# A change to a kernel

A Trainium2 kernel in raw Bass. Each change is traced through the code before it is run; then its result is given, and at the end why.

## The inputs

The reference program's inputs, by name, type and shape:

~~~text
L0_attn_x: float32 [4, 512, 128]
L0_attn_w_qkv: float32 [384, 128]
L0_attn_w_o: float32 [128, 128]
L0_ffn_Wqkv: float32 [6, 128, 3072]
L0_ffn_q_scale: float32 [6, 64]
L0_ffn_k_scale: float32 [6, 64]
L0_ffn_Wo: float32 [6, 1024, 128]
L0_ffn_ln_g: float32 [6, 128]
L0_ffn_ln_b: float32 [6, 128]
L0_ffn_W1: float32 [6, 128, 682]
L0_ffn_b1: float32 [6, 682]
L0_ffn_W2: float32 [6, 341, 128]
L0_ffn_b2: float32 [6, 128]
~~~

## The kernel

This version passes the check below. Parts that the changes do not touch are left out, as marked.

~~~python
from contextlib import ExitStack
import concourse.bass as bass
import numpy as np
from concourse import mybir
F32 = mybir.dt.float32
BF16 = mybir.dt.bfloat16
F32R = mybir.dt.float32r
ALU = mybir.AluOpType
ACT = mybir.ActivationFunctionType
AX_X = mybir.AxisListType.X
P = 128
SEQS, SEQ = 4, 512
TPS = SEQ // P
DEPTH = 6
PASSES = 2
HEADS, DH = 16, 64
INNER = HEADS * DH
HALF = INNER // 2
UH = HEADS // 2
PAIRS = UH // 2
WIN = 32
WPT = P // WIN
KEYS = 2 * WIN
HID = int(P * 4 * 2 / 3)
CHUNKS = [(c, min(P, HID - c)) for c in range(0, HID, P)]
NCH = len(CHUNKS)
UPS = 2 * TPS
UPL = UPS * SEQS
UPP = UPL * DEPTH
QK_SCALE = 8.0
DV = DH + 1
NORM_LIMIT = 1e12
EPS = 1e-5
MASKED = -1e30
ONE, DMA_ONE = 1, 16
BLOCKS = 6
HS = SEQ // 2
MEAN_AT, VAR_AT, SPREAD_AT, GATED_AT, DOWN_AT = 3, 4, 5, 6, 7
TAIL = UPS
def rotary_base():
    half = np.arange(0, DH, 2, dtype=np.float32)
    inv_freq = (1.0 / np.float32(10000.0) ** (half / np.float32(DH))).astype(np.float32)
    t = np.arange(SEQ, dtype=np.float32)
    freqs = t[:, None] * inv_freq[None, :]
    freqs = np.concatenate([freqs, freqs], -1)
    base = (half + 0.4 * DH) / (1.4 * DH)
    power = (t - SEQ // 2) / (WIN // 2)
    scale = base[None, :].astype(np.float64) ** power[:, None]
    scale = np.concatenate([scale, scale], -1)
    cos, sin = np.cos(freqs.astype(np.float64)), np.sin(freqs.astype(np.float64))
    sign = np.where(np.arange(DH) < DH // 2, 1.0, -1.0)
    out = np.empty((2, 2, SEQ, DH))
    for qk, s in enumerate((scale, 1.0 / scale)):
        out[0, qk] = cos * s
        out[1, qk] = sin * s * sign
    out = out.reshape(2, 2, TPS, P, DH).transpose(3, 2, 0, 1, 4)
    return np.ascontiguousarray(out.astype(np.float32))
def score_mask():
    ws, hp, q, first, g, key = np.meshgrid(
        np.arange(2), np.arange(2), np.arange(WIN), np.arange(2), np.arange(2), np.arange(KEYS), indexing="ij")
    prev = key < WIN
    seen = np.where(prev, key >= q, key - WIN <= q)
    seen &= ~((first == 0) & (g == 0) & (ws == 0) & prev)
    return np.where(seen, 0.0, MASKED).reshape(P, 2, 2 * KEYS)
def build(nc, x, w_qkv, w_o, Wqkv, Wo, W1, W2, scales_dram, vecs_dram, rot_dram, mask_dram, ident_dram, out):
    ctx = ExitStack()
    with ctx:
        def sb(name, shape, dt=F32):
            return ctx.enter_context(nc.sbuf_tensor(name, shape, dt))
        def sem(name):
            return ctx.enter_context(nc.semaphore(name))
# ... lines 72 to 75 left out
        minus_half = sb("minus_half", [P, UH * 2])
# ... lines 77 to 92 left out
        xs_hi = [sb(f"xs_hi{i}", [P, SEQ], F32R) for i in range(2)]
        xs_lo = [sb(f"xs_lo{i}", [P, SEQ], F32R) for i in range(2)]
        sq = sb("sq", [P, 2 * UH, DH])
        sq_half = sb("sq_half", [P, 2 * UH, DH // 2])
        rotated = sb("rotated", [P, 4, 2, UH, DH])
        rot_c = [rotated[:, h, :, :, :] for h in range(2)]
        rot_s = [rotated[:, 2 + h, :, :, :] for h in range(2)]
        xtok = rotated[:, 0:2, :, :, :].rearrange("p i a h d -> p (i a h d)").rearrange("p (n d) -> p n d", d=P)
        mac_fd = [rotated[:, s, 0, :, :].rearrange("p h d -> p (h d)") for s in range(SEQS)]
        mac_sq = [rotated[:, s, 1, :, :].rearrange("p h d -> p (h d)") for s in range(SEQS)]
        ss = [sb(f"ss{h}", [P, 2 * UH]) for h in range(2)]
        rn = [sb(f"rn{h}", [P, 2 * UH]) for h in range(2)]
        qt = [sb(f"qt{h}", [P, PAIRS, P]) for h in range(2)]
        kt = [sb(f"kt{h}", [P, PAIRS, WIN + SEQ]) for h in range(2)]
        vn = [sb(f"vn{h}", [P, UH, DV]) for h in range(2)]
# ... lines 108 to 120 left out
        var = sb("var", [P, TPS])
        rstd = sb("rstd", [P, TPS])
# ... lines 123 to 132 left out
        tr0, tr1, s_ps, f_ps = (ctx.enter_context(nc.psum_tensor(n, [P, 512], F32)) for n in ("tr0", "tr1", "s_ps", "f_ps"))
        o_ps = ctx.enter_context(nc.psum_tensor("o_ps", [P, 2, 512], F32))
        qk_ps = ctx.enter_context(nc.psum_tensor("qk_ps", [P, 2, 512], F32))
        wide = [tr0, tr1, f_ps, s_ps]
        gated_banks = [tr0, tr1, f_ps]
        consts_in = sem("consts_in")
        consts_ready = sem("consts_ready")
        zeros_ready = sem("zeros_ready")
# ... lines 141 to 152 left out
        w1_split = sem("w1_split")
        xs_in = sem("xs_in")
        xs_hi_ready = sem("xs_hi_ready")
        xs_split = sem("xs_split")
        qk_ready = sem("qk_ready")
        v_ready = sem("v_ready")
        sq_ready = sem("sq_ready")
        halved = sem("halved")
        ss_ready = sem("ss_ready")
        rot_parts = sem("rot_parts")
        rot_added = sem("rot_added")
        rn_ready = sem("rn_ready")
        qkn_ready = sem("qkn_ready")
# ... lines 166 to 170 left out
        max_ready = sem("max_ready")
        dif_ready = sem("dif_ready")
# ... lines 173 to 180 left out
        rden_ready = sem("rden_ready")
        on_ready = sem("on_ready")
        otp_ready = sem("otp_ready")
        ot_ready = sem("ot_ready")
        y_ready = sem("y_ready")
        y_added = sem("y_added")
# ... lines 187 to 191 left out
        fvar_ready = sem("fvar_ready")
        frstd_ready = sem("frstd_ready")
        frb_ready = sem("frb_ready")
        fn_ready = sem("fn_ready")
        fn_hi_ready = sem("fn_hi_ready")
        fn_split = sem("fn_split")
        gated_ps = sem("gated_ps")
        gate_ready = sem("gate_ready")
        hid_ready = sem("hid_ready")
# ... lines 201 to 219 left out
        def slots(p):
            return range(p * UPP - 2, (p + 1) * UPP + TAIL)
        def live(p, u):
            return p * UPP <= u < (p + 1) * UPP
        def ffn_of(p, n, at):
            it = n // UPS - 1
            return it if n % UPS == at and p * SEQS * DEPTH <= it < (p + 1) * SEQS * DEPTH else None
        def staged_for(p, n, at):
            it = n // UPS + 1
            return it if live(p, n) and n % UPS == at and it < (p + 1) * SEQS * DEPTH else None
        def layer_slot(p, n):
            return (n // UPL, n % UPL) if live(p, n) else (0, -1)
        def layers_done(p, it):
            return max(0, it - SEQS * (p * DEPTH) - SEQS + 1) + p * SEQS * DEPTH
# ... lines 234 to 245 left out
            def load_wo(g):
                sp.wait_ge(y_ready, ONE + UPL * max(0, g - 1))
                sp.dma_start(wo[g % 2][:, :, :, :, :].rearrange("p c g b n -> p (c g b n)"), Wo[g % DEPTH, :, :]).then_inc(wo_in, 16)
            def load_w1(g):
                sp.wait_ge(w1_split, ONE + g)
                sp.dma_start(w1[:, :], W1[g % DEPTH, :, :]).then_inc(w1_in, 16)
# ... lines 252 to 313 left out
            sp.wait_ge(out_done, 16)
        @block.gpsimd
        def _(pool):
            for released in (halved, rn_ready, rot_added, w1_split, frstd_ready):
                pool.sem_inc(released, ONE)
            for h in range(2):
                nc.gpsimd.memset(vtail[h][:, :, :], 0.0).then_inc(zeros_ready, 1)
                nc.gpsimd.memset(kt[h][:, :, :], 0.0).then_inc(zeros_ready, 1)
                nc.gpsimd.memset(vn[h][:, :, DH:DV], 1.0).then_inc(zeros_ready, 1)
            nc.gpsimd.memset(mean_mat[:, :], 1.0 / P).then_inc(zeros_ready, 1)
            nc.gpsimd.memset(minus_half[:, :], -0.5).then_inc(zeros_ready, 1)
            nc.gpsimd.memset(xs[:, 0:1], 0.0).then_inc(zeros_ready, 1)
            nc.gpsimd.memset(fs[:, 0:1], 0.0).then_inc(zeros_ready, 1)
            pool.wait_ge(zeros_ready, 10)
            def split_low(g, b):
                k = g * BLOCKS + b
# ... lines 330 to 333 left out
            def split_w1(g):
                pool.wait_ge(w1_hi_ready, g + 1)
                nc.gpsimd.tensor_tensor(w1_lo[:, :], w1[:, :], w1_hi[:, :], ALU.subtract).then_inc(w1_split, 1)
            def rotary_tables(g, t):
                pool.wait_ge(rot_parts, ONE + UPL * max(0, g - 1))
                pool.wait_ge(vecs_in, 32)
                pool.wait_ge(consts_in, 48)
                nc.gpsimd.tensor_tensor(rot[g % 2][:, t, :, :, :].rearrange("p c a d -> p c (a d)"),
                                        rot_base[:, t, :, :, :].rearrange("p c a d -> p c (a d)"),
                                        scales[:, g % DEPTH, :, :].rearrange("p a d -> p (a d)").unsqueeze(1).to_broadcast([P, 2, 2 * DH]),
                                        ALU.mult).then_inc(rot_ready, 1)
            def half_squares(U):
                pool.wait_ge(sq_ready, ONE + U + 1)
                pool.wait_ge(ss_ready, ONE + U)
                nc.gpsimd.tensor_tensor(sq_half[:, :, :], sq[:, :, 0:DH // 2], sq[:, :, DH // 2:DH], ALU.add).then_inc(halved, 1)
            def add_rotated(U):
                pool.wait_ge(rot_parts, ONE + U + 1)
                h = U % 2
                nc.gpsimd.tensor_tensor(rot_c[h], rot_c[h], rot_s[h], ALU.add).then_inc(rot_added, 1)
            def inverse_norms(U):
                pool.wait_ge(ss_ready, ONE + U + 1)
                pool.wait_ge(qkn_ready, ONE + max(0, U - 1))
                h = U % 2
                nc.gpsimd.tensor_tensor(rn[h][:, :], ss[h][:, :], minus_half[:, :], ALU.pow).then_inc(rn_ready, 1)
            def macaron_std(n):
                s = n % SEQS
                pool.wait_ge(mvar_ready, n + 1)
                nc.gpsimd.tensor_tensor(mac_rstd[:, s, :], mac_var[:, s, :], minus_half[:, 0:TPS], ALU.pow).then_inc(mrstd_ready, 1)
            for t in range(TPS):
                rotary_tables(0, t)
            for b in range(BLOCKS):
                split_low(0, b)
            for p in range(PASSES):
                for s in range(SEQS):
                    macaron_std(2 * p * SEQS + s)
                for n in slots(p):
                    if live(p, n + 2):
                        half_squares(n + 2)
                    g, m = layer_slot(p, n)
                    if m == 9:
                        split_w1(g)
# ... lines 375 to 378 left out
                            rotary_tables(g + 1, (m - 13) // 4)
                    if live(p, n + 2):
                        add_rotated(n + 2)
                        inverse_norms(n + 2)
                    if (it := ffn_of(p, n, VAR_AT)) is not None:
                        pool.wait_ge(fvar_ready, ONE + it + 1)
                        nc.gpsimd.tensor_tensor(rstd[:, :], var[:, :], minus_half[:, 0:TPS], ALU.pow).then_inc(frstd_ready, 1)
                if p == 0:
                    for s in range(SEQS):
                        macaron_std(SEQS + s)
        @block.scalar
        def _(act):
            for released in (sq_ready, qt_ready, kt_ready, prob_ready, pt_ready, vn_ready, ot_ready, fd_ready, fsq_ready,
                             fn_hi_ready, gate_ready):
                act.sem_inc(released, ONE)
            act.wait_ge(consts_in, 48)
            nc.scalar.activation(ident16[:, :], ident[:, :], ACT.Copy).then_inc(consts_ready, 1)
# ... lines 396 to 398 left out
            def macaron_squares(n):
                s = n % SEQS
                act.wait_ge(mcen_ready, n + 1)
                nc.scalar.activation(mac_sq[s], wide[s][:, :], ACT.Square).then_inc(msq_ready, 1)
                nc.scalar.activation(mac_fd[s], wide[s][:, :], ACT.Copy).then_inc(mfd_ready, 1)
            def split_high(g, b):
                k = g * BLOCKS + b
                act.wait_ge(block_in[k % 2], 16 * (k // 2 + 1))
                act.wait_ge(v_ready, ONE + UPL * max(0, g - 1))
                nc.scalar.activation(wqkv_hi[g % 2][:, b * HALF:(b + 1) * HALF], staging[k % 2][:, :], ACT.Copy
                                     ).then_inc(wqkv_hi_ready, 1)
            def split_w1_high(g):
                act.wait_ge(w1_in, 16 * g + 16)
                act.wait_ge(gated_ps, ONE + 2 * NCH * SEQS * g)
                nc.scalar.activation(w1_hi[:, :], w1[:, :], ACT.Copy).then_inc(w1_hi_ready, 1)
            def tokens_high(it):
                act.wait_ge(xs_in, 32 * it + 32)
                act.wait_ge(v_ready, ONE + UPS * max(0, it - 1))
                nc.scalar.activation(xs_hi[it % 2][:, :], xs[:, :], ACT.Copy).then_inc(xs_hi_ready, 1)
            def squares(U):
                act.wait_ge(qk_ready, ONE + U + 1)
                act.wait_ge(halved, ONE + U)
                nc.scalar.activation(sq[:, :, :].rearrange("p a d -> p (a d)"), qk_ps[:, :, :].rearrange("p a n -> p (a n)"),
                                     ACT.Square).then_inc(sq_ready, 1)
            def queries(U):
                act.wait_ge(qtp_ready, ONE + U + 1)
                act.wait_ge(s_ready, ONE + max(0, U - 1))
                nc.scalar.activation(qt[U % 2][:, :, :].rearrange("p a n -> p (a n)"), tr0[:, :], ACT.Copy).then_inc(qt_ready, 1)
            def keys(U):
                act.wait_ge(ktp_ready, ONE + U + 1)
                at = WIN + U // 2 % TPS * P
                nc.scalar.activation(kt[U % 2][:, :, at:at + P], tr1[:, :].rearrange("p (a n) -> p a n", a=PAIRS),
                                     ACT.Copy).then_inc(kt_ready, 1)
            def exps(U):
                act.wait_ge(dif_ready, ONE + U + 1)
                nc.scalar.activation(prob[U % 2][:, :, :], prob[U % 2][:, :, :], ACT.Exp, scale=QK_SCALE).then_inc(prob_ready, 1)
            def values(U):
                TG, h = U // 2, U % 2
                act.wait_ge(v_ready, ONE + U + 1)
                act.wait_ge(vs_in[h], TG * 16 + DMA_ONE)
                act.wait_ge(vtail_in[h], TG * 16 + DMA_ONE)
                act.wait_ge(o_ready, ONE + max(0, U - 1))
                nc.scalar.activation(vn[h][:, :, 0:DH], tr0[:, :].rearrange("p (h d) -> p h d", d=DH), ACT.Copy).then_inc(vn_ready, 1)
            def weights_out(U):
                act.wait_ge(ptp_ready, ONE + U + 1)
                act.wait_ge(o_ready, ONE + max(0, U - 1))
                nc.scalar.activation(pt[U % 2][:, :, :].rearrange("p a n -> p (a n)"), tr1[:, :], ACT.Copy).then_inc(pt_ready, 1)
            def outputs(U):
                act.wait_ge(otp_ready, ONE + U + 1)
                act.wait_ge(y_ready, ONE + max(0, U - 1))
                nc.scalar.activation(ot[U % 2][:, :, :, :, :, :].rearrange("p a b c d q -> p (a b c d q)"), tr0[:, :],
                                     ACT.Copy).then_inc(ot_ready, 1)
            def centred(it):
                act.wait_ge(fcen_ready, ONE + it + 1)
                nc.scalar.activation(fsq[:, :], f_ps[:, :], ACT.Square).then_inc(fsq_ready, 1)
                nc.scalar.activation(fd[:, :], f_ps[:, :], ACT.Copy).then_inc(fd_ready, 1)
            def normed_high(it):
                l = it // SEQS % DEPTH
                act.wait_ge(fn_ready, ONE + it + 1)
                act.wait_ge(gated_ps, ONE + 2 * NCH * it)
                nc.scalar.activation(fn_hi[:, :], fd[:, :], ACT.Identity, bias=vecs[:, l, 1:2]).then_inc(fn_hi_ready, 1)
            def gates(it):
                l = it // SEQS % DEPTH
                for i in range(2 * NCH):
                    j, (_, m) = i // 2, CHUNKS[i // 2]
                    k = 2 * NCH * it + i
                    act.wait_ge(gated_ps, ONE + k + 1)
                    act.wait_ge(hid_ready, ONE + max(0, k - 2))
                    nc.scalar.activation(gate[i % 3][0:m, :], gated_banks[i % 3][0:m, HS:SEQ], ACT.Gelu,
                                         bias=vecs[0:m, l, 3 + NCH + j:4 + NCH + j]).then_inc(gate_ready, 1)
            for b in range(BLOCKS):
                split_high(0, b)
            act.wait_ge(vecs_in, 32)
            for p in range(PASSES):
                for s in range(SEQS):
                    macaron_squares(2 * p * SEQS + s)
                act.wait_ge(zeros_ready, 10)
                tokens_high(p * SEQS * DEPTH)
                for n in slots(p):
                    if live(p, n):
                        queries(n)
                        keys(n)
                    if live(p, n - 1):
                        exps(n - 1)
                    if live(p, n + 2):
                        squares(n + 2)
                    if live(p, n):
                        values(n)
                    if live(p, n - 1):
                        weights_out(n - 1)
                    g, m = layer_slot(p, n)
                    if g + 1 < PASSES * DEPTH and m >= 0 and m % 4 == 2 and m // 4 < BLOCKS:
                        split_high(g + 1, m // 4)
                    if m == 8:
                        split_w1_high(g)
                    if live(p, n - 2):
                        outputs(n - 2)
                    if (it := staged_for(p, n, 1)) is not None:
                        tokens_high(it)
                    if (it := ffn_of(p, n, MEAN_AT)) is not None:
                        centred(it)
                    if (it := ffn_of(p, n, SPREAD_AT)) is not None:
                        normed_high(it)
                    if (it := ffn_of(p, n, GATED_AT)) is not None:
                        gates(it)
                if p == 0:
                    for s in range(SEQS):
                        macaron_squares(SEQS + s)
                    act.wait_ge(tw_ready, 1)
                    nc.scalar.activation(wvT[:, :], tr0[:, 0:P], ACT.Copy)
                    nc.scalar.activation(woT[:, :], tr0[:, P:2 * P], ACT.Copy).then_inc(tw_out, 1)
                    act.wait_ge(vsum_ps, 1)
                    nc.scalar.activation(vsum[:, :], tr1[:, 0:SEQS], ACT.Copy).then_inc(vsum_ready, 1)
# ... lines 512 to 514 left out
                                     ACT.Copy).then_inc(tokens_ready, 1)
        @block.vector
        def _(dve):
            for released in (ss_ready, rot_parts, qkn_ready, max_ready, dif_ready, rden_ready, on_ready, y_added, xs_split,
                             fvar_ready, fn_ready, fn_split, hid_ready, xa_ready):
                dve.sem_inc(released, ONE)
            dve.wait_ge(consts_in, 48)
            dve.wait_ge(zeros_ready, 10)
            nc.vector.tensor_tensor(centre_mat[:, :], ident[:, :], mean_mat[:, :], ALU.subtract).then_inc(consts_ready, 1)
            dve.wait_ge(vecs_in, 32)
            def macaron_variance(n):
# ... lines 526 to 532 left out
            def macaron_ln(n0):
                for s in range(SEQS):
                    macaron_variance(n0 + s)
                for s in range(SEQS):
                    macaron_out(n0 + s)
            def tokens_low(it):
                dve.wait_ge(xs_hi_ready, it + 1)
                nc.vector.tensor_tensor(xs_lo[it % 2][:, :], xs[:, :], xs_hi[it % 2][:, :].bitcast(F32), ALU.subtract
                                        ).then_inc(xs_split, 1)
            def rotate(U):
                h, t, g = U % 2, U // 2 % TPS, U // UPL
                dve.wait_ge(sq_ready, ONE + U + 1)
                dve.wait_ge(ktp_ready, ONE + max(0, U - 1))
                if U % UPL == 0:
                    dve.wait_ge(rot_ready, TPS * (g + 1))
                src = qk_ps[:, :, :].rearrange("p a (h d) -> p a h d", d=DH)
                def part(sin, lo, n):
                    return rot[g % 2][:, t, sin, :, lo:lo + n].unsqueeze(2).to_broadcast([P, 2, UH, n])
                nc.vector.tensor_tensor(rot_c[h], src, part(0, 0, DH), ALU.mult)
                H2 = DH // 2
                dve.wait_ge(rot_added, ONE + max(0, U - 1))
                for lo in (0, H2):
                    to = H2 - lo
                    last = nc.vector.tensor_tensor(rot_s[h][:, :, :, to:to + H2], src[:, :, :, lo:lo + H2], part(1, lo, H2), ALU.mult)
                last.then_inc(rot_parts, 1)
            def square_sums(U):
                dve.wait_ge(halved, ONE + U + 1)
                dve.wait_ge(rn_ready, ONE + max(0, U - 1))
                nc.vector.tensor_reduce(ss[U % 2][:, :], sq_half[:, :, :], AX_X, ALU.add).then_inc(ss_ready, 1)
            def normalise(U):
                h = U % 2
                dve.wait_ge(rot_added, ONE + U + 1)
                dve.wait_ge(rn_ready, ONE + U + 1)
                folded = rot_c[h].rearrange("p a h d -> p (a h) d")
                nc.vector.scalar_tensor_tensor(folded, rn[h][:, :].unsqueeze(2).to_broadcast([P, 2 * UH, DH]), NORM_LIMIT,
                                               folded, ALU.min, ALU.mult).then_inc(qkn_ready, 1)
            def row_maxima(U):
                dve.wait_ge(s_ready, ONE + U + 1)
                nc.vector.tensor_reduce(row_max[U % 2][:, :], s_ps[:, :].rearrange("p (a k) -> p a k", k=KEYS), AX_X, ALU.max
                                        ).then_inc(max_ready, 1)
            def differences(U):
                dve.wait_ge(max_ready, ONE + U + 1)
                dve.wait_ge(ptp_ready, ONE + max(0, U - 1))
                nc.vector.tensor_tensor(prob[U % 2][:, :, :], s_ps[:, :].rearrange("p (a k) -> p a k", k=KEYS),
                                        row_max[U % 2][:, :].unsqueeze(2).to_broadcast([P, 2 * PAIRS, KEYS]), ALU.subtract
                                        ).then_inc(dif_ready, 1)
            def weighed():
                return o_ps[:, :, 0:PAIRS * DV].rearrange("p g (a d) -> p g a d", d=DV)
            def output_norm(U):
                dve.wait_ge(o_ready, ONE + U + 1)
                nc.vector.reciprocal(rden[:, :, :].unsqueeze(3), weighed()[:, :, :, DH:DV]).then_inc(rden_ready, 1)
                dve.wait_ge(rden_ready, ONE + U + 1)
                dve.wait_ge(otp_ready, ONE + max(0, U - 1))
                nc.vector.tensor_tensor(on[U % 2][:, :, :, :], weighed()[:, :, :, 0:DH],
                                        rden[:, :, :].unsqueeze(3).to_broadcast([P, 2, PAIRS, DH]), ALU.mult).then_inc(on_ready, 1)
            def add_output(U):
                dve.wait_ge(y_ready, ONE + U + 1)
                dve.wait_ge(y_added, ONE + U)
                s, t = U // UPS % SEQS, U // 2 % TPS
                cols = xa[:, s, t * P:(t + 1) * P]
                nc.vector.tensor_tensor(cols, tr1[:, 0:P], cols, ALU.add).then_inc(y_added, 1)
            def variance(it):
                dve.wait_ge(fvarp_ready, ONE + it + 1)
                nc.vector.tensor_scalar(var[:, :], f_ps[:, 0:TPS], EPS, None, ALU.add).then_inc(fvar_ready, 1)
            def spread(it):
                l = it // SEQS % DEPTH
                dve.wait_ge(frb_ready, ONE + it + 1)
                nc.vector.scalar_tensor_tensor(fd[:, :], fd[:, :], vecs[:, l, 0:1], f_ps[:, :], ALU.mult, ALU.mult).then_inc(fn_ready, 1)
            def normed_low(it):
                l = it // SEQS % DEPTH
                dve.wait_ge(fn_hi_ready, ONE + it + 1)
                nc.vector.scalar_tensor_tensor(fn_lo[:, :], fd[:, :], vecs[:, l, 1:2], fn_hi[:, :].bitcast(F32), ALU.add, ALU.subtract
                                               ).then_inc(fn_split, 1)
            def hidden(it):
                l = it // SEQS % DEPTH
                for i in range(2 * NCH):
                    j, (_, m) = i // 2, CHUNKS[i // 2]
                    half = slice((i % 2) * HS, (i % 2 + 1) * HS)
                    dve.wait_ge(gate_ready, ONE + 2 * NCH * it + i + 1)
                    nc.vector.scalar_tensor_tensor(hid[j][0:m, half], gated_banks[i % 3][0:m, 0:HS], vecs[0:m, l, 3 + j:4 + j],
                                                   gate[i % 3][0:m, :], ALU.add, ALU.mult).then_inc(hid_ready, 1)
            def add_ffn(it):
                l, s = it // SEQS % DEPTH, it % SEQS
                dve.wait_ge(fy_ready, ONE + it + 1)
                nc.vector.scalar_tensor_tensor(xa[:, s, :], f_ps[:, :], vecs[:, l, 2:3], xa[:, s, :], ALU.add, ALU.add).then_inc(xa_ready, 1)
            for p in range(PASSES):
                if p == 0:
                    dve.wait_ge(x0_ready, SEQS)
                macaron_ln(2 * p * SEQS)
                tokens_low(p * SEQS * DEPTH)
                for n in slots(p):
                    if live(p, n + 2):
                        rotate(n + 2)
                        square_sums(n + 2)
                    if live(p, n + 1):
                        normalise(n + 1)
                    if live(p, n - 2):
                        add_output(n - 2)
                    if live(p, n):
                        row_maxima(n)
                        differences(n)
                    if live(p, n - 1):
                        output_norm(n - 1)
                    if (it := staged_for(p, n, 1)) is not None:
                        tokens_low(it)
                    if (it := ffn_of(p, n, VAR_AT)) is not None:
                        variance(it)
                    if (it := ffn_of(p, n, SPREAD_AT)) is not None:
                        spread(it)
                        normed_low(it)
                    if (it := ffn_of(p, n, GATED_AT)) is not None:
                        hidden(it)
                    if (it := ffn_of(p, n, DOWN_AT)) is not None:
                        add_ffn(it)
                dve.wait_ge(xa_ready, ONE + SEQS * DEPTH * (p + 1))
                for s in range(SEQS):
                    nc.vector.scalar_tensor_tensor(x0[:, s, :], xa[:, s, :], 0.5, x0[:, s, :], ALU.mult, ALU.add
# ... lines 650 to 660 left out
        def _(pe):
# ... lines 662 to 671 left out
            def macaron_ln(n0):
                for s in range(SEQS):
                    pe.wait_ge(x0_ready, SEQS * (n0 // SEQS + 1))
                    nc.tensor.matmul(wide[s][:, :], centre_mat[:, :], x0[:, s, :], start=True, stop=True).then_inc(mcen_ready, 1)
                for s in range(SEQS):
                    pe.wait_ge(mfd_ready, n0 + s + 1)
                    for c in range(TPS):
                        last = nc.tensor.matmul(wide[s][:, c:c + 1], mac_sq[s][:, c * P:(c + 1) * P], mean_mat[:, 0:1],
                                                start=True, stop=True)
                    last.then_inc(mvarp_ready, 1)
                for s in range(SEQS):
                    pe.wait_ge(mrstd_ready, n0 + s + 1)
                    for c in range(TPS):
                        last = nc.tensor.matmul(wide[s][:, c * P:(c + 1) * P], mac_rstd[:, s, c:c + 1].to_broadcast([P, P]),
                                                ident[:, :], start=True, stop=True)
                    last.then_inc(mrb_ready, 1)
            def project(dst, U, part):
                it, h, g, t = U // UPS, U % 2, U // UPL, U // 2 % TPS
                tok = slice(t * P, (t + 1) * P)
                hi, lo = xs_hi[it % 2][:, tok], xs_lo[it % 2][:, tok]
                cols = slice(part * INNER + h * HALF, part * INNER + (h + 1) * HALF)
                nc.tensor.matmul(dst, hi, wqkv_hi[g % 2][:, cols], start=True, stop=False)
                nc.tensor.matmul(dst, hi, wqkv_lo[g % 2][:, cols], start=False, stop=False)
                return nc.tensor.matmul(dst, lo, wqkv_hi[g % 2][:, cols], start=False, stop=True)
            def project_qk(U):
                pe.wait_ge(rot_parts, ONE + U)
                if U % UPS == 0:
                    pe.wait_ge(xs_split, ONE + U // UPS + 1)
                if U % UPL == 0:
                    pe.wait_ge(wqkv_split, BLOCKS * (U // UPL + 1))
                project(qk_ps[:, 0, :], U, 0)
                project(qk_ps[:, 1, :], U, 1).then_inc(qk_ready, 1)
            def project_v(U):
                pe.wait_ge(qt_ready, ONE + U + 1)
                project(tr0[:, :], U, 2).then_inc(v_ready, 1)
            def heads_major(p, U):
                h = U % 2
                pe.wait_ge(qkn_ready, ONE + U + 1)
                if live(p, U - 3):
                    pe.wait_ge(ot_ready, ONE + U - 2)
                else:
                    pe.wait_ge(vn_ready, ONE + U)
                if (it := ffn_of(p, U - 1, GATED_AT)) is not None:
                    pe.wait_ge(hid_ready, ONE + 2 * NCH * (it + 1))
                for a in range(PAIRS):
                    last = nc.tensor.transpose(tr0[:, a * P:(a + 1) * P],
                                               rot_c[h][:, 0, 2 * a:2 * a + 2, :].rearrange("p h d -> p (h d)"), ident[:, :])
                last.then_inc(qtp_ready, 1)
                if live(p, U - 3):
                    pe.wait_ge(y_added, ONE + U - 2)
                else:
                    pe.wait_ge(kt_ready, ONE + U)
                    pe.wait_ge(pt_ready, ONE + max(p * UPP, U - 1))
                for a in range(PAIRS):
                    last = nc.tensor.transpose(tr1[:, a * P:(a + 1) * P],
                                               rot_c[h][:, 1, 2 * a:2 * a + 2, :].rearrange("p h d -> p (h d)"), ident[:, :])
                last.then_inc(ktp_ready, 1)
            def scores(U):
                h, t = U % 2, U // 2 % TPS
                pe.wait_ge(dif_ready, ONE + U)
                nc.tensor.matmul(s_ps[:, :], ident16[:, :], mask[:, min(t, 1), :].unsqueeze(1).to_broadcast([P, PAIRS, 2 * KEYS]),
                                 start=True, stop=False, skip_group_check=True)
# ... lines 734 to 746 left out
            def prob_major(p, U):
                pe.wait_ge(prob_ready, ONE + U + 1)
                if live(p, U + 1):
                    pe.wait_ge(kt_ready, ONE + U + 2)
                else:
                    pe.wait_ge(y_added, ONE + U - 1)
                for a in range(PAIRS):
                    last = nc.tensor.transpose(tr1[:, a * P:(a + 1) * P],
                                               prob[U % 2][:, 2 * a:2 * a + 2, :].rearrange("p g k -> p (g k)"), ident[:, :])
                last.then_inc(ptp_ready, 1)
# ... lines 757 to 809 left out
            def spread(it):
                pe.wait_ge(frstd_ready, ONE + it + 1)
                for c in range(TPS):
                    last = nc.tensor.matmul(f_ps[:, c * P:(c + 1) * P], rstd[:, c:c + 1].to_broadcast([P, P]), ident[:, :],
                                            start=True, stop=True)
                last.then_inc(frb_ready, 1)
            def gated(p, n, it):
                pe.wait_ge(fn_split, ONE + it + 1)
                pe.wait_ge(ot_ready, ONE + min(n - 1, (p + 1) * UPP))
                pe.wait_ge(y_added, ONE + min(n - 1, (p + 1) * UPP))
                pe.wait_ge(w1_split, ONE + it // SEQS + 1)
                for i in range(2 * NCH):
                    c, m = CHUNKS[i // 2]
                    half = slice((i % 2) * HS, (i % 2 + 1) * HS)
                    if i >= 3:
                        pe.wait_ge(hid_ready, ONE + 2 * NCH * it + i - 2)
                    for part in range(2):
                        dst = gated_banks[i % 3][0:m, part * HS:(part + 1) * HS]
                        cols = slice(part * HID + c, part * HID + c + m)
                        nc.tensor.matmul(dst, w1_hi[:, cols], fn_hi[:, half], start=True, stop=False)
                        nc.tensor.matmul(dst, w1_hi[:, cols], fn_lo[:, half], start=False, stop=False)
                        last = nc.tensor.matmul(dst, w1_lo[:, cols], fn_hi[:, half], start=False, stop=True)
                    last.then_inc(gated_ps, 1)
# ... lines 833 to 838 left out
            for p in range(PASSES):
                macaron_ln(2 * p * SEQS)
                pe.wait_ge(mac_ready, 2 * p * SEQS + SEQS)
                for n in slots(p):
                    if live(p, n):
                        heads_major(p, n)
                    if live(p, n + 2):
                        project_qk(n + 2)
                    if live(p, n):
                        project_v(n)
                    if live(p, n - 1):
                        prob_major(p, n - 1)
                    if live(p, n):
# ... lines 852 to 892 left out
def wo_rows_by_pair(w):
    return w.reshape(DEPTH, HEADS // 4, 2, 2, DH, P).transpose(0, 2, 4, 1, 3, 5).reshape(DEPTH, P, -1)
def kernel(**inputs):
# ... lines 896 to 916 left out
    args = [nc.dram_tensor(name, a.shape, mybir.dt.from_np(a.dtype), kind="ExternalInput").ap()
            for name, a in arrays.items()]
    out = nc.dram_tensor("out", (SEQS * SEQ, P), F32, kind="ExternalOutput").ap()
# ... lines 920 to 923 left out
~~~

## The check

Each version is built for the chip and then run in the instruction-level simulator with its race detector on. The run must end, and the outputs must be finite and agree with the reference within bounds. A version can fail by a data race, a semaphore race, a deadlock, NaN or inf, wrong values, a read of memory that it has not written, or a refusal by the build. The simulator fills memory that was never written with NaN and refuses most reads of bytes that still belong to an earlier tile.

## Change 1, to the kernel above

~~~diff
--- before.py
+++ after.py
@@ -29,14 +29,14 @@
 UPP = UPL * DEPTH
 QK_SCALE = 8.0
 DV = DH + 1
-NORM_LIMIT = 1e12
+SQUARE_FLOOR = 1e-24
 EPS = 1e-5
 MASKED = -1e30
 ONE, DMA_ONE = 1, 16
 BLOCKS = 6
 HS = SEQ // 2
-MEAN_AT, VAR_AT, SPREAD_AT, GATED_AT, DOWN_AT = 3, 4, 5, 6, 7
-TAIL = UPS
+MEAN_AT, VAR_AT, SPREAD_AT, NORM_AT, GATED_AT, DOWN_AT, ADD_AT = 3, 4, 5, 6, 7, 8, 9
+TAIL = UPS + 2
 def rotary_base():
     half = np.arange(0, DH, 2, dtype=np.float32)
     inv_freq = (1.0 / np.float32(10000.0) ** (half / np.float32(DH))).astype(np.float32)
@@ -54,7 +54,7 @@
         out[0, qk] = cos * s
         out[1, qk] = sin * s * sign
     out = out.reshape(2, 2, TPS, P, DH).transpose(3, 2, 0, 1, 4)
-    return np.ascontiguousarray(out.astype(np.float32))
+    return np.ascontiguousarray(0.5 * out.astype(np.float32))
 def score_mask():
     ws, hp, q, first, g, key = np.meshgrid(
         np.arange(2), np.arange(2), np.arange(WIN), np.arange(2), np.arange(2), np.arange(KEYS), indexing="ij")
@@ -93,7 +93,6 @@
         xs_hi = [sb(f"xs_hi{i}", [P, SEQ], F32R) for i in range(2)]
         xs_lo = [sb(f"xs_lo{i}", [P, SEQ], F32R) for i in range(2)]
         sq = sb("sq", [P, 2 * UH, DH])
-        sq_half = sb("sq_half", [P, 2 * UH, DH // 2])
         rotated = sb("rotated", [P, 4, 2, UH, DH])
         rot_c = [rotated[:, h, :, :, :] for h in range(2)]
         rot_s = [rotated[:, 2 + h, :, :, :] for h in range(2)]
@@ -101,7 +100,12 @@
         mac_fd = [rotated[:, s, 0, :, :].rearrange("p h d -> p (h d)") for s in range(SEQS)]
         mac_sq = [rotated[:, s, 1, :, :].rearrange("p h d -> p (h d)") for s in range(SEQS)]
         ss = [sb(f"ss{h}", [P, 2 * UH]) for h in range(2)]
-        rn = [sb(f"rn{h}", [P, 2 * UH]) for h in range(2)]
+        ss_raw = sb("ss_raw", [P, 2 * UH])
+        ss_log = sb("ss_log", [P, 2 * UH])
+        guess = [sb(f"guess{h}", [P, 2 * UH]) for h in range(2)]
+        three = sb("three", [P, 2 * UH])
+        residue = sb("residue", [P, 2 * UH])
+        rn = sb("rn", [P, 2 * UH])
         qt = [sb(f"qt{h}", [P, PAIRS, P]) for h in range(2)]
         kt = [sb(f"kt{h}", [P, PAIRS, WIN + SEQ]) for h in range(2)]
         vn = [sb(f"vn{h}", [P, UH, DV]) for h in range(2)]
@@ -134,7 +138,7 @@
         o_ps = ctx.enter_context(nc.psum_tensor("o_ps", [P, 2, 512], F32))
         qk_ps = ctx.enter_context(nc.psum_tensor("qk_ps", [P, 2, 512], F32))
         wide = [tr0, tr1, f_ps, s_ps]
-        gated_banks = [tr0, tr1, f_ps]
+        gated_banks = [f_ps, tr0, tr1]
         consts_in = sem("consts_in")
         consts_ready = sem("consts_ready")
         zeros_ready = sem("zeros_ready")
@@ -157,7 +161,10 @@
         qk_ready = sem("qk_ready")
         v_ready = sem("v_ready")
         sq_ready = sem("sq_ready")
-        halved = sem("halved")
+        summed = sem("summed")
+        logs_ready = sem("logs_ready")
+        guess_ready = sem("guess_ready")
+        newton_step = sem("newton_step")
         ss_ready = sem("ss_ready")
         rot_parts = sem("rot_parts")
         rot_added = sem("rot_added")
@@ -222,8 +229,8 @@
         def live(p, u):
             return p * UPP <= u < (p + 1) * UPP
         def ffn_of(p, n, at):
-            it = n // UPS - 1
-            return it if n % UPS == at and p * SEQS * DEPTH <= it < (p + 1) * SEQS * DEPTH else None
+            it = (n - at) // UPS - 1
+            return it if (n - at) % UPS == 0 and p * SEQS * DEPTH <= it < (p + 1) * SEQS * DEPTH else None
         def staged_for(p, n, at):
             it = n // UPS + 1
             return it if live(p, n) and n % UPS == at and it < (p + 1) * SEQS * DEPTH else None
@@ -314,12 +321,13 @@
             sp.wait_ge(out_done, 16)
         @block.gpsimd
         def _(pool):
-            for released in (halved, rn_ready, rot_added, w1_split, frstd_ready):
+            for released in (rn_ready, rot_added, qkn_ready, w1_split, frstd_ready):
                 pool.sem_inc(released, ONE)
             for h in range(2):
                 nc.gpsimd.memset(vtail[h][:, :, :], 0.0).then_inc(zeros_ready, 1)
                 nc.gpsimd.memset(kt[h][:, :, :], 0.0).then_inc(zeros_ready, 1)
                 nc.gpsimd.memset(vn[h][:, :, DH:DV], 1.0).then_inc(zeros_ready, 1)
+            nc.gpsimd.memset(three[:, :], 3.0)
             nc.gpsimd.memset(mean_mat[:, :], 1.0 / P).then_inc(zeros_ready, 1)
             nc.gpsimd.memset(minus_half[:, :], -0.5).then_inc(zeros_ready, 1)
             nc.gpsimd.memset(xs[:, 0:1], 0.0).then_inc(zeros_ready, 1)
@@ -342,19 +350,28 @@
                                         rot_base[:, t, :, :, :].rearrange("p c a d -> p c (a d)"),
                                         scales[:, g % DEPTH, :, :].rearrange("p a d -> p (a d)").unsqueeze(1).to_broadcast([P, 2, 2 * DH]),
                                         ALU.mult).then_inc(rot_ready, 1)
-            def half_squares(U):
-                pool.wait_ge(sq_ready, ONE + U + 1)
-                pool.wait_ge(ss_ready, ONE + U)
-                nc.gpsimd.tensor_tensor(sq_half[:, :, :], sq[:, :, 0:DH // 2], sq[:, :, DH // 2:DH], ALU.add).then_inc(halved, 1)
             def add_rotated(U):
                 pool.wait_ge(rot_parts, ONE + U + 1)
                 h = U % 2
                 nc.gpsimd.tensor_tensor(rot_c[h], rot_c[h], rot_s[h], ALU.add).then_inc(rot_added, 1)
             def inverse_norms(U):
-                pool.wait_ge(ss_ready, ONE + U + 1)
-                pool.wait_ge(qkn_ready, ONE + max(0, U - 1))
                 h = U % 2
-                nc.gpsimd.tensor_tensor(rn[h][:, :], ss[h][:, :], minus_half[:, :], ALU.pow).then_inc(rn_ready, 1)
+                pool.wait_ge(guess_ready, ONE + U + 1)
+                nc.gpsimd.tensor_tensor(residue[:, :], guess[h][:, :], guess[h][:, :], ALU.mult).then_inc(newton_step, 1)
+                pool.wait_ge(newton_step, 3 * U + 1)
+                nc.gpsimd.tensor_tensor(residue[:, :], residue[:, :], ss[h][:, :], ALU.mult).then_inc(newton_step, 1)
+                pool.wait_ge(newton_step, 3 * U + 2)
+                nc.gpsimd.tensor_tensor(residue[:, :], three[:, :], residue[:, :], ALU.subtract).then_inc(newton_step, 1)
+                pool.wait_ge(newton_step, 3 * U + 3)
+                pool.wait_ge(qkn_ready, ONE + U)
+                nc.gpsimd.tensor_tensor(rn[:, :], guess[h][:, :], residue[:, :], ALU.mult).then_inc(rn_ready, 1)
+            def normalise(U):
+                h = U % 2
+                pool.wait_ge(rn_ready, ONE + U + 1)
+                pool.wait_ge(rot_added, ONE + U + 1)
+                folded = rot_c[h].rearrange("p a h d -> p (a h) d")
+                nc.gpsimd.tensor_tensor(folded, folded, rn[:, :].unsqueeze(2).to_broadcast([P, 2 * UH, DH]), ALU.mult
+                                        ).then_inc(qkn_ready, 1)
             def macaron_std(n):
                 s = n % SEQS
                 pool.wait_ge(mvar_ready, n + 1)
@@ -367,8 +384,12 @@
                 for s in range(SEQS):
                     macaron_std(2 * p * SEQS + s)
                 for n in slots(p):
-                    if live(p, n + 2):
-                        half_squares(n + 2)
+                    if live(p, n + 1):
+                        inverse_norms(n + 1)
+                        normalise(n + 1)
+                    if (it := ffn_of(p, n, VAR_AT + 1)) is not None:
+                        pool.wait_ge(fvar_ready, ONE + it + 1)
+                        nc.gpsimd.tensor_tensor(rstd[:, :], var[:, :], minus_half[:, 0:TPS], ALU.pow).then_inc(frstd_ready, 1)
                     g, m = layer_slot(p, n)
                     if m == 9:
                         split_w1(g)
@@ -379,17 +400,13 @@
                             rotary_tables(g + 1, (m - 13) // 4)
                     if live(p, n + 2):
                         add_rotated(n + 2)
-                        inverse_norms(n + 2)
-                    if (it := ffn_of(p, n, VAR_AT)) is not None:
-                        pool.wait_ge(fvar_ready, ONE + it + 1)
-                        nc.gpsimd.tensor_tensor(rstd[:, :], var[:, :], minus_half[:, 0:TPS], ALU.pow).then_inc(frstd_ready, 1)
                 if p == 0:
                     for s in range(SEQS):
                         macaron_std(SEQS + s)
         @block.scalar
         def _(act):
             for released in (sq_ready, qt_ready, kt_ready, prob_ready, pt_ready, vn_ready, ot_ready, fd_ready, fsq_ready,
-                             fn_hi_ready, gate_ready):
+                             fn_hi_ready, gate_ready, guess_ready):
                 act.sem_inc(released, ONE)
             act.wait_ge(consts_in, 48)
             nc.scalar.activation(ident16[:, :], ident[:, :], ACT.Copy).then_inc(consts_ready, 1)
@@ -417,9 +434,16 @@
                 nc.scalar.activation(xs_hi[it % 2][:, :], xs[:, :], ACT.Copy).then_inc(xs_hi_ready, 1)
             def squares(U):
                 act.wait_ge(qk_ready, ONE + U + 1)
-                act.wait_ge(halved, ONE + U)
+                act.wait_ge(summed, ONE + U)
                 nc.scalar.activation(sq[:, :, :].rearrange("p a d -> p (a d)"), qk_ps[:, :, :].rearrange("p a n -> p (a n)"),
                                      ACT.Square).then_inc(sq_ready, 1)
+            def first_guess(U):
+                h = U % 2
+                act.wait_ge(ss_ready, ONE + U + 1)
+                nc.scalar.activation(ss_log[:, :], ss[h][:, :], ACT.Ln).then_inc(logs_ready, 1)
+                act.wait_ge(logs_ready, U + 1)
+                act.wait_ge(rn_ready, ONE + max(0, U - 1))
+                nc.scalar.activation(guess[h][:, :], ss_log[:, :], ACT.Exp, scale=-0.5).then_inc(guess_ready, 1)
             def queries(U):
                 act.wait_ge(qtp_ready, ONE + U + 1)
                 act.wait_ge(s_ready, ONE + max(0, U - 1))
@@ -469,6 +493,7 @@
             for b in range(BLOCKS):
                 split_high(0, b)
             act.wait_ge(vecs_in, 32)
+            nc.scalar.preload_act_table_set("natural_log_exp_and_others")
             for p in range(PASSES):
                 for s in range(SEQS):
                     macaron_squares(2 * p * SEQS + s)
@@ -477,30 +502,35 @@
                 for n in slots(p):
                     if live(p, n):
                         queries(n)
-                        keys(n)
                     if live(p, n - 1):
                         exps(n - 1)
+                    if live(p, n + 1):
+                        first_guess(n + 1)
+                    if live(p, n):
+                        keys(n)
                     if live(p, n + 2):
                         squares(n + 2)
                     if live(p, n):
                         values(n)
                     if live(p, n - 1):
                         weights_out(n - 1)
+                    if live(p, n - 2):
+                        outputs(n - 2)
                     g, m = layer_slot(p, n)
                     if g + 1 < PASSES * DEPTH and m >= 0 and m % 4 == 2 and m // 4 < BLOCKS:
                         split_high(g + 1, m // 4)
                     if m == 8:
                         split_w1_high(g)
-                    if live(p, n - 2):
-                        outputs(n - 2)
                     if (it := staged_for(p, n, 1)) is not None:
                         tokens_high(it)
                     if (it := ffn_of(p, n, MEAN_AT)) is not None:
                         centred(it)
-                    if (it := ffn_of(p, n, SPREAD_AT)) is not None:
+                    if (it := ffn_of(p, n, NORM_AT)) is not None:
                         normed_high(it)
                     if (it := ffn_of(p, n, GATED_AT)) is not None:
+                        nc.scalar.preload_act_table_set("gelu_and_others")
                         gates(it)
+                        nc.scalar.preload_act_table_set("natural_log_exp_and_others")
                 if p == 0:
                     for s in range(SEQS):
                         macaron_squares(SEQS + s)
@@ -515,7 +545,7 @@
                                      ACT.Copy).then_inc(tokens_ready, 1)
         @block.vector
         def _(dve):
-            for released in (ss_ready, rot_parts, qkn_ready, max_ready, dif_ready, rden_ready, on_ready, y_added, xs_split,
+            for released in (summed, ss_ready, rot_parts, max_ready, dif_ready, rden_ready, on_ready, y_added, xs_split,
                              fvar_ready, fn_ready, fn_split, hid_ready, xa_ready):
                 dve.sem_inc(released, ONE)
             dve.wait_ge(consts_in, 48)
@@ -556,16 +586,13 @@
                     last = nc.vector.tensor_tensor(rot_s[h][:, :, :, to:to + H2], src[:, :, :, lo:lo + H2], part(1, lo, H2), ALU.mult)
                 last.then_inc(rot_parts, 1)
             def square_sums(U):
-                dve.wait_ge(halved, ONE + U + 1)
+                h = U % 2
+                dve.wait_ge(sq_ready, ONE + U + 1)
+                dve.wait_ge(ss_ready, ONE + U)
+                nc.vector.tensor_reduce(ss_raw[:, :], sq[:, :, :], AX_X, ALU.add).then_inc(summed, 1)
+                dve.wait_ge(summed, ONE + U + 1)
                 dve.wait_ge(rn_ready, ONE + max(0, U - 1))
-                nc.vector.tensor_reduce(ss[U % 2][:, :], sq_half[:, :, :], AX_X, ALU.add).then_inc(ss_ready, 1)
-            def normalise(U):
-                h = U % 2
-                dve.wait_ge(rot_added, ONE + U + 1)
-                dve.wait_ge(rn_ready, ONE + U + 1)
-                folded = rot_c[h].rearrange("p a h d -> p (a h) d")
-                nc.vector.scalar_tensor_tensor(folded, rn[h][:, :].unsqueeze(2).to_broadcast([P, 2 * UH, DH]), NORM_LIMIT,
-                                               folded, ALU.min, ALU.mult).then_inc(qkn_ready, 1)
+                nc.vector.tensor_scalar(ss[h][:, :], ss_raw[:, :], SQUARE_FLOOR, None, ALU.max).then_inc(ss_ready, 1)
             def row_maxima(U):
                 dve.wait_ge(s_ready, ONE + U + 1)
                 nc.vector.tensor_reduce(row_max[U % 2][:, :], s_ps[:, :].rearrange("p (a k) -> p a k", k=KEYS), AX_X, ALU.max
@@ -621,29 +648,29 @@
                 macaron_ln(2 * p * SEQS)
                 tokens_low(p * SEQS * DEPTH)
                 for n in slots(p):
+                    if live(p, n - 3):
+                        add_output(n - 3)
+                    if (it := ffn_of(p, n, GATED_AT + 1)) is not None:
+                        hidden(it)
+                    if live(p, n - 2):
+                        output_norm(n - 2)
+                    if (it := staged_for(p, n, 2)) is not None:
+                        tokens_low(it)
+                    if (it := ffn_of(p, n, VAR_AT + 1)) is not None:
+                        variance(it)
+                    if (it := ffn_of(p, n, SPREAD_AT + 1)) is not None:
+                        spread(it)
+                    if (it := ffn_of(p, n, NORM_AT + 1)) is not None:
+                        normed_low(it)
+                    if (it := ffn_of(p, n, ADD_AT)) is not None:
+                        add_ffn(it)
                     if live(p, n + 2):
                         rotate(n + 2)
-                        square_sums(n + 2)
-                    if live(p, n + 1):
-                        normalise(n + 1)
-                    if live(p, n - 2):
-                        add_output(n - 2)
                     if live(p, n):
                         row_maxima(n)
                         differences(n)
-                    if live(p, n - 1):
-                        output_norm(n - 1)
-                    if (it := staged_for(p, n, 1)) is not None:
-                        tokens_low(it)
-                    if (it := ffn_of(p, n, VAR_AT)) is not None:
-                        variance(it)
-                    if (it := ffn_of(p, n, SPREAD_AT)) is not None:
-                        spread(it)
-                        normed_low(it)
-                    if (it := ffn_of(p, n, GATED_AT)) is not None:
-                        hidden(it)
-                    if (it := ffn_of(p, n, DOWN_AT)) is not None:
-                        add_ffn(it)
+                    if live(p, n + 2):
+                        square_sums(n + 2)
                 dve.wait_ge(xa_ready, ONE + SEQS * DEPTH * (p + 1))
                 for s in range(SEQS):
                     nc.vector.scalar_tensor_tensor(x0[:, s, :], xa[:, s, :], 0.5, x0[:, s, :], ALU.mult, ALU.add
@@ -704,7 +731,7 @@
             def project_v(U):
                 pe.wait_ge(qt_ready, ONE + U + 1)
                 project(tr0[:, :], U, 2).then_inc(v_ready, 1)
-            def heads_major(p, U):
+            def query_heads(p, U):
                 h = U % 2
                 pe.wait_ge(qkn_ready, ONE + U + 1)
                 if live(p, U - 3):
@@ -712,16 +739,20 @@
                 else:
                     pe.wait_ge(vn_ready, ONE + U)
                 if (it := ffn_of(p, U - 1, GATED_AT)) is not None:
-                    pe.wait_ge(hid_ready, ONE + 2 * NCH * (it + 1))
+                    pe.wait_ge(hid_ready, ONE + 2 * NCH * it + 5)
                 for a in range(PAIRS):
                     last = nc.tensor.transpose(tr0[:, a * P:(a + 1) * P],
                                                rot_c[h][:, 0, 2 * a:2 * a + 2, :].rearrange("p h d -> p (h d)"), ident[:, :])
                 last.then_inc(qtp_ready, 1)
+            def key_heads(p, U):
+                h = U % 2
                 if live(p, U - 3):
                     pe.wait_ge(y_added, ONE + U - 2)
                 else:
                     pe.wait_ge(kt_ready, ONE + U)
                     pe.wait_ge(pt_ready, ONE + max(p * UPP, U - 1))
+                if (it := ffn_of(p, U - 1, GATED_AT)) is not None:
+                    pe.wait_ge(hid_ready, ONE + 2 * NCH * (it + 1))
                 for a in range(PAIRS):
                     last = nc.tensor.transpose(tr1[:, a * P:(a + 1) * P],
                                                rot_c[h][:, 1, 2 * a:2 * a + 2, :].rearrange("p h d -> p (h d)"), ident[:, :])
@@ -815,12 +846,14 @@
                 last.then_inc(frb_ready, 1)
             def gated(p, n, it):
                 pe.wait_ge(fn_split, ONE + it + 1)
-                pe.wait_ge(ot_ready, ONE + min(n - 1, (p + 1) * UPP))
-                pe.wait_ge(y_added, ONE + min(n - 1, (p + 1) * UPP))
                 pe.wait_ge(w1_split, ONE + it // SEQS + 1)
                 for i in range(2 * NCH):
                     c, m = CHUNKS[i // 2]
                     half = slice((i % 2) * HS, (i % 2 + 1) * HS)
+                    if i == 1:
+                        pe.wait_ge(ot_ready, ONE + min(n - 1, (p + 1) * UPP))
+                    if i == 2:
+                        pe.wait_ge(y_added, ONE + min(n - 1, (p + 1) * UPP))
                     if i >= 3:
                         pe.wait_ge(hid_ready, ONE + 2 * NCH * it + i - 2)
                     for part in range(2):
@@ -840,11 +873,15 @@
                 macaron_ln(2 * p * SEQS)
                 pe.wait_ge(mac_ready, 2 * p * SEQS + SEQS)
                 for n in slots(p):
-                    if live(p, n):
-                        heads_major(p, n)
-                    if live(p, n + 2):
+                    after_gated = ffn_of(p, n - 1, GATED_AT) is not None
+                    if live(p, n + 2) and after_gated:
                         project_qk(n + 2)
                     if live(p, n):
+                        query_heads(p, n)
+                    if live(p, n + 2) and not after_gated:
+                        project_qk(n + 2)
+                    if live(p, n):
+                        key_heads(p, n)
                         project_v(n)
                     if live(p, n - 1):
                         prob_major(p, n - 1)
~~~

### Trace

1. Hunks in order.
 - Constants: `NORM_LIMIT` out, `SQUARE_FLOOR` in; `GATED_AT` 6→7, `DOWN_AT` 7→8; new `NORM_AT`=6, `ADD_AT`=9; `TAIL`=10.
 - `rotary_base` is halved.
 - SBUF: `sq_half` and two `rn` out; `ss_raw`, `ss_log`, `guess[2]`, `three`, `residue`, one `rn` in.
 - `gated_banks` becomes f_ps, tr0, tr1.
 - Semaphores: `halved` out; `summed`, `logs_ready`, `guess_ready`, `newton_step` in.
 - `ffn_of` subtracts `at` before dividing.
 - GpSimd: `three` memset, Newton step, `normalise`; the rstd pow moves to VAR_AT+1.
 - ScalarE: `first_guess`, table preloads, reordered slot.
 - VectorE: new `square_sums`, reordered slot.
 - TensorE: `heads_major` split in two; `gated` waits moved inside its loop; `project_qk` moved.

2. Arithmetic. guess g = exp(-0.5·ln ss), and `rn` = g·(3 − g²·ss), which is twice 1/sqrt(ss) after one Newton step. Both sine and cosine tables, for q and k, carry 0.5, while `sq` comes from unrotated `qk_ps`. The factors cancel. At ss = 1e-24, g is about 1e12, g² about 1e24 and g²·ss about 1, all finite in fp32. The old cap of 1e12 equals the new floor.

3. `three` has no increment: is it visible to the first subtract? Later memsets on the same engine raise `zeros_ready` to 6+4 = 10, and `pool.wait_ge(zeros_ready, 10)` follows. The Trainium skill has each Q7 core start the next instruction after finishing its own share, so completion of the later memset covers `three`; the subtract also reads partitions written by the same core.

4. Newton semaphores. For U=0 the waits are 1, 2, 3; for U=1 they are 4, 5, 6; for U=383 they are 1150 to 1152. `newton_step` starts at 0 with three increments per unit, matching `3 * U + k`. Each in-place `residue` read waits on the previous write. Can step one of U+1 overwrite `residue` while `rn` of U reads it? `normalise(U)` has already waited `rn_ready, ONE + U + 1` on this queue. Single `rn`: its write for U waits `qkn_ready, ONE + U`, so normalise(U-1) has read it.

5. `ss`, `ss_raw`, `sq`, `guess`. `ss_raw` is rewritten after `ss_ready, ONE + U`; `ss[h]` after `rn_ready` covers U-2, whose `rn` follows both the log and the residue product. `sq` is rewritten after `summed, ONE + U`. `guess[h]` also waits for rn(U-2).
 `ss_log` has no explicit wait between Exp(U-1) and Ln(U). In slot n, `queries(n)` precedes `first_guess(n+1)` and waits `qtp_ready`(n), which needs qkn(n), rn(n), guess(n). So Exp(n) is complete before Ln(n+1).

6. Rotation buffers. The moved `normalise` waits rn and rot_added. `rotate(U)` waits `ktp_ready, ONE + max(0, U - 1)`, so key_heads(U-2) has read `rot_c[h]`, and that followed normalise(U-2). `rot_s` keeps its `rot_added` wait. The GpSimd operands are SBUF only, with a broadcast of the kind `rotary_tables` already uses, so the rule against PSUM there holds.

7. Cycle test, a middle slot n. TensorE `query_heads(n)` needs qkn(n): GpSimd slot n-1, fed by ScalarE `first_guess(n)` in slot n-1, fed by VectorE `square_sums(n)` in slot n-2. `key_heads(n)` needs add_output(n-3), the first item of VectorE slot n. ScalarE `keys(n)` then `squares(n+2)` release `rotate(n+2)`, whose ktp wait is also on slot n's key_heads. `square_sums(n+2)` needs rn(n), from GpSimd slot n-1. No edge returns.
 First trips: slot -2 runs project_qk(0), squares(0), rotate(0), square_sums(0), add_rotated(0); slot -1 runs first_guess(0), inverse_norms(0), normalise(0); slot 0 transposes unit 0. The release increments cover U=0.

8. Attention outputs now run a slot later: `output_norm(n-2)`, `add_output(n-3)`. The relation between them on VectorE is unchanged: add_output(U-1) still precedes output_norm(U). `prob_major(191)` at n=192 waits `y_added, ONE + 190`, meaning add_output(189), which is VectorE slot 192's first work. weigh_values, out_major and project_out are left out, so their own waits cannot be read here.

9. FFN timing, it=0: ScalarE centred at slot 11; VectorE variance and GpSimd rstd at 13; VectorE spread and ScalarE normed_high at 14; normed_low at 15; gates at ScalarE slot 15; hidden at 16; add_ffn at 17. TensorE's frb comes from slot 13 if its omitted call keeps SPREAD_AT. GpSimd's rstd follows inverse_norms(14), whose guess comes from ScalarE slot 13 after queries(13), and VectorE variance stands before rotate(15). The new operands are produced before use.

10. Gated banks. Does i=0 write f_ps too early? `fn_split` follows normed_low, which waits fn_hi, which waits `fn_ready`, so spread's f_ps read is done. For slot m, i=1 writes tr0 after outputs(m-2), which ScalarE runs before gates in slot m. i=2 writes tr1 after add_output(m-2), the first VectorE item of slot m+1, before hidden. That slot is reached because what square_sums(m+2) needs of ScalarE's slot m, squares(m+2), stands ahead of gates. Then i=3,4,5 wait for hidden 0,1,2.
 HID = 341 gives NCH=3, six items. tr0 holds i=1 and 4, so query_heads waits five hidden results; tr1 holds 2 and 5, so key_heads waits six. Different-engine accesses of each bank are thus ordered.

11. After gated, `project_qk(n+2)` comes first. It waits rotate(n+1), which itself waited squares(n+1), so qk_ps is free; both were issued in slot n-1. The early move breaks no reader.

12. Tails and weights. Last it=23 gives hidden at 200 and add_ffn at 201; slots end at 192+9 = 201. In pass 1 `ffn_of` rejects it below 24. `split_w1_high` at m=8 stays after slot 7's gated. The next FFN's centre is two slots after add_ffn, and add_output of its sequence's last unit comes one slot later than add_ffn on VectorE. `tokens_low` at slot 2 still precedes project_qk at slot 6.
 centre, down, stage_tokens, shift_ffn and load_w2 are left out; the printed slot distances give them room.

13. Tables and space. The Trainium skill says `natural_log_exp_and_others` holds both functions and gelu has its own set, and that the compiler back end places needed loads; the preload sets match the following uses. The skill does not describe `preload_act_table_set` itself, a small risk. SBUF removes 2048+128 bytes per partition and adds 448, a decrease.

14. Weighing. No fault is met in the printed lines. The riskiest new access is gated i=0 into f_ps with no output waits, closed by `pe.wait_ge(fn_split, ONE + it + 1)`; next is `ss_log`, closed through `qtp_ready`. The residual risk is in omitted waits and the preload call. The forecast is a pass.

Verdict before the run: it passes the check (chance of passing: 80 in 100).

### Result

The version failed with a data race.

~~~text
PsumBankConflict: PSUM bank conflict (core 0): PE WRITE(tr1) and the earlier DVE READ(tr1) both use PSUM bank 1, partitions 0-31, and nothing orders them: the earlier instruction is DVE instruction #2176 and engine PE is only synchronized with DVE instructions through #2173.
Prior Instruction I-26289 : DVE TensorScalarPtr wait:S[gate_ready]>=139 out=[dt.float32@hid2_set+256:[[512, 85], [1, 256]]] in=[dt.float32@tr1_set:[[512, 85], [1, 256]], dt.float32@vecs_set+50:[[54, 85], [1, 1]], dt.float32@gate2_set:[[256, 85], [1, 256]]] op0=AluOpType.add reverse0=False op1=AluOpType.mult reverse1=False apply_transpose=False is_tensor_scalar_addr=False is_scalar_tensor_tensor=True is_tensor_tensor_scan=False negate_second_output=False  update:S[hid_ready]++1
Current Instruction I-54523 :  PE Matmult wait:S[y_added]>=191 out=[dt.float32@tr1_set:[[512, 128], [1, 128]]] in=[dt.float32@ident_set:[[128, 128], [1, 128]], dt.float32@prob1_set:[[512, 128], [1, 128]]] start_tensor_calc=True stop_tensor_calc=True is_transpose=True tile_size=(128, 128) tile_position=(0, 0) 
~~~

## Trying a fix

The DVE read waits for `gate_ready` 139 = 1 + 6·22 + 5 + 1: `hidden(22)`, i=5, on tr1. The PE write waits for `y_added` 191: `prob_major` of U=191 in slot 192. `GATED_AT` 6→7 puts `gated` for it=22 in slot 191 and `hidden(22)` in VectorE slot 192, after `add_output(189)`, which alone supplies 191. Unit 192 is not live, so `key_heads`, holder of the new `hid_ready` wait, does not run, and the else branch never waits for hidden. Before the change, slot 191's `heads_major` gave that order. A repair needs all six hidden results before this transpose, in both passes (it=22 and 46); the else branch is the first tr1 writer there. Later tr0 writers likely follow `output_norm(190)`, behind hidden.

~~~diff
--- before.py
+++ after.py
@@ -782,4 +782,6 @@
                 else:
                     pe.wait_ge(y_added, ONE + U - 1)
+                    if (it := ffn_of(p, U, GATED_AT)) is not None:
+                        pe.wait_ge(hid_ready, ONE + 2 * NCH * (it + 1))
                 for a in range(PAIRS):
                     last = nc.tensor.transpose(tr1[:, a * P:(a + 1) * P],
~~~

For U=191 the new wait is 1 + 6·23 = 139, raised by `hidden(22)` i=5; for U=383 it is 283. The matmuls and gates it needs stand in slot 191, ahead of `prob_major` in slot 192, and hidden follows `add_output(189)`, already awaited, so no cycle forms. No storage is added. What remains is a second fault in the tail, pass 1 or the left-out waits, especially a tr0 write in slot 192; middle slots already ran clean. Chance of passing: 85 in 100.

The patched version passed the check.

The run confirms that the added wait orders `hidden(22)` before `prob_major(191)`, and that no second fault hid behind it in the simulator; the patched version was not run on a chip. It cures the fault, and the whole change stays. It gives up the overlap of that transpose with the last hidden results in slot 192 and its pass 1 twin. The printed code shows no other place to mend. The remark on later `tr0` writers is a guess at left-out lines, marked likely. TensorE's call of `gated` is left out as well; its slot 191 is inferred from `GATED_AT` and the printed ScalarE call of `gates`.

## Why change 1 failed

The rule that decides is on the Trainium skill's PSUM page: a TensorE write and a VectorE read of one bank and quadrant do not overlap safely. Before the change, `heads_major(191)` was live in the slot after `gated(22)` and waited for all its hidden results. A chip is exposed too (not run): nothing makes the transpose wait for that read, so the read may collide or see overwritten data.

The trace in hindsight. Step 10 went wrong: "tr1 holds 2 and 5, so key_heads waits six. Different-engine accesses of each bank are thus ordered." It assumed that `query_heads` and `key_heads` run in the slot after every `gated`. `if live(p, n):` guards both calls, while `prob_major` is guarded by `live(p, n - 1)`.

Step 8 had the pair almost in hand: it placed `prob_major(191)` beside add_output(189), "VectorE slot 192's first work", but did not ask what VectorE does next. By step 9's own slot arithmetic that is `hidden(it)` for it=22.

To carry over. When a stage's slot constant moves in a software pipeline, evaluate the guard of every call that carries the stage's bank-release wait at the last units of a pass, and see which later writer of that bank runs when the call is skipped.
